# A change to a kernel

A Trainium2 kernel in raw Bass. Each change is traced through the code before it is run; then its result is given, and at the end why.

## The inputs

From the reference program:

~~~python
kernel_name = 'mk_adaln_d1_jaxref_r8_610ca8'
~~~

The reference program's inputs, by name, type and shape:

~~~text
L0_attn_hidden_states: float32 [1, 1024, 512]
L0_attn_scales_q: float32 [4, 4096]
L0_attn_scales_k: float32 [4, 1024]
L0_attn_scales_v: float32 [4, 1024]
L0_attn_scales_o: float32 [32, 512]
L0_attn_qw_q: int32 [512, 4096]
L0_attn_qw_k: int32 [512, 1024]
L0_attn_qw_v: int32 [512, 1024]
L0_attn_qw_o: int32 [4096, 512]
L0_ffn_W_gate: float16 [1792, 512]
L0_ffn_W_up: float16 [1792, 512]
L0_ffn_W_down: float16 [512, 1792]
L0_c: float32 [1, 512]
L0_wmod: float32 [512, 3072]
~~~

## The kernel

This version passes the check below. Parts that the changes do not touch are left out, as marked.

~~~python
from contextlib import ExitStack
import concourse.bass as bass
from concourse import mybir
ALU = mybir.AluOpType
ACT = mybir.ActivationFunctionType
AX = mybir.AxisListType
F32 = mybir.dt.float32
F32R = mybir.dt.float32r
BF16 = mybir.dt.bfloat16
F16 = mybir.dt.float16
I32 = mybir.dt.int32
P = 128
S, H = 1024, 512
NH, NKV, HD = 32, 8, 128
HPG = NH // NKV
M = 1792
KT = H // P
ST = S // P
QB = 512
NB = S // QB
TPB = QB // P
UNITS = NB * HPG
TILES = UNITS * TPB
JOBS = 2 + 2 * HPG
JWK, JWV, JWQ, JWO = 0, 1, 2, 2 + HPG
SCALE = float(HD) ** -0.5
# ... lines 27 to 30 left out
def f32(ap):
    return ap.bitcast(F32)
# ... lines 33 to 35 left out
    def sbuf(self, name, shape, dt=F32):
        return self.ctx.enter_context(self.nc.sbuf_tensor(name, shape, dt))
    def psum(self, name, shape, dt=F32):
        return self.ctx.enter_context(self.nc.psum_tensor(name, shape, dt))
    def sem(self, name):
        return self.ctx.enter_context(self.nc.semaphore(name))
def normalise_phase(nc, tag, x_dram, x_sb, wmod_dram, c_dram, ident, hT_hi, hT_lo):
    ctx = ExitStack()
    with ctx:
        al = Allocator(nc, ctx)
        sbuf, psum, sem = al.sbuf, al.psum, (lambda n: al.sem(tag + n))
# ... lines 47 to 74 left out
        def _(dve):
# ... lines 76 to 95 left out
            dve.tensor_scalar(scale1[:, :], ps_mod[:, KT:2 * KT], 1.0, None, ALU.add).then_inc(mod_copied, 1)
            for n in range(NB * KT):
# ... lines 98 to 100 left out
                dve.tensor_tensor(hT_lo[:, kt, c], z[:, n % 2, :], f32(hT_hi[:, kt, c]),
                                  ALU.subtract).then_inc(lo_done, 1)
        @block.scalar
        def _(act):
            for b in range(NB):
                half = slice(b * TPB, (b + 1) * TPB)
                act.wait_ge(var_done, b + 1)
                act.activation(std[:, half], std[:, half], ACT.Sqrt).then_inc(std_done, 1)
# ... lines 109 to 111 left out
            for n in range(NB * KT):
                b, kt = n // KT, n % KT
# ... lines 114 to 116 left out
                act.activation(z[:, n % 2, :], ps_t[:, n % 2, :], ACT.Identity, bias=mod[:, kt:kt + 1],
                               scale=scale1[:, kt:kt + 1]).then_inc(modulated, 1)
                act.wait_ge(modulated, n + 1)
                act.copy(hT_hi[:, kt, b * QB:(b + 1) * QB], z[:, n % 2, :]).then_inc(hi_done, 1)
        @block.tensor
        def _(pe):
            pe.wait_ge(silu_done, 1)
            for j in range(2 * KT):
                for kt in range(KT):
                    mm = pe.matmul(ps_mod[:, j:j + 1], wmod[:, kt, j * P:(j + 1) * P], c_silu[:, kt:kt + 1],
                                   start=(kt == 0), stop=(kt == KT - 1))
            mm.then_inc(mod_ready, 1)
            for n in range(NB * KT):
                b, kt = n // KT, n % KT
# ... lines 131 to 134 left out
                for t in range(TPB):
                    mm = pe.transpose(ps_t[:, n % 2, t * P:(t + 1) * P], xn[:, b * TPB + t, kt * P:(kt + 1) * P],
                                      ident[:, :])
                mm.then_inc(turned, 1)
def chunks_of(n):
    b, t = n // (HPG * TPB), n % TPB
    first = n if b == 0 else HPG * TPB + 2 * (n - HPG * TPB)
    width = b * TPB + t + 1
    return [(first + k, TPB * k, min(TPB, width - TPB * k)) for k in range(b + 1)]
CHUNKS = HPG * TPB * 3
def attention_phase(nc, hT_hi, hT_lo, acc, ident, identb, maskb, wjobs, sjobs, cos_dram, sin_dram, r_scratch):
    ctx = ExitStack()
    with ctx:
        al = Allocator(nc, ctx)
        sbuf, psum, sem = al.sbuf, al.psum, al.sem
        cosT, sinT = sbuf("cosT", [P, S]), sbuf("sinT", [P, S])
        kT_hi, kT_lo = sbuf("kT_hi", [P, S], F32R), sbuf("kT_lo", [P, S], F32R)
        v_hi, v_lo = sbuf("v_hi", [P, ST, HD], F32R), sbuf("v_lo", [P, ST, HD], F32R)
        wk_hi, wk_lo = sbuf("wk_hi", [P, KT, HD], F32R), sbuf("wk_lo", [P, KT, HD], F32R)
        wv_hi, wv_lo = sbuf("wv_hi", [P, KT, HD], F32R), sbuf("wv_lo", [P, KT, HD], F32R)
        wq_hi = [sbuf(f"wq_hi{h}", [P, KT, HD], F32R) for h in range(HPG)]
        wq_lo = [sbuf(f"wq_lo{h}", [P, KT, HD], F32R) for h in range(HPG)]
        wo_hi = [sbuf(f"wo_hi{h}", [P, H], F32R) for h in range(HPG)]
        wo_lo = [sbuf(f"wo_lo{h}", [P, H], F32R) for h in range(HPG)]
# ... lines 159 to 167 stand in the diff
        r_spread = sbuf("r_spread", [P, 2, QB])
        neg_max = sbuf("neg_max", [P, 2])
        row_sum = sbuf("row_sum", [P, 2, TPB])
        row_recip = sbuf("row_recip", [P, 2, TPB])
# ... lines 172 to 178 stand in the diff
            sem(n) for n in ("k_proj", "k_swapped", "k_cos", "k_sin", "k_roped", "k_hi_done", "k_lo_done"))
        v_proj, v_copied, v_turned, v_hi_done, v_lo_done = (
            sem(n) for n in ("v_proj", "v_copied", "v_turned", "v_hi_done", "v_lo_done"))
        q_proj, q_swapped, q_cos, q_sin, q_roped, q_hi_done, q_lo_done = (
            sem(n) for n in ("q_proj", "q_swapped", "q_cos", "q_sin", "q_roped", "q_hi_done", "q_lo_done"))
        scores_ready, max_ready, probs_ready = sem("scores_ready"), sem("max_ready"), sem("probs_ready")
        turn_ready, turn_hi, turn_lo = sem("turn_ready"), sem("turn_hi"), sem("turn_lo")
        recip_ready, r_stored, r_loaded = sem("recip_ready"), sem("r_stored"), sem("r_loaded")
        ctx_ready, ctx_scaled, ctx_hi_done, ctx_lo_done = (
# ... lines 188 to 204 stand in the diff
            elif k == JWV:
                hi, lo = wv_hi, wv_lo
            elif k < JWO:
                hi, lo = wq_hi[k - JWQ], wq_lo[k - JWQ]
# ... lines 209 to 444 stand in the diff
                out = SCORES[n % 2]
                if t == 0:
# ... lines 447 to 455 stand in the diff
                for c0 in range(0, width, 512):
# ... lines 457 to 471 stand in the diff
                    mm.then_inc(turn_ready, 1)
            def times_v(g, u, side):
# ... lines 474 to 480 stand in the diff
                for j in range(tiles):
                    at = j + TPB * (1 - b)
                    pe.matmul(CTX[:, c], v_hi[:, j, :], pT_hi[:, at, c], start=(j == 0), stop=False)
                    pe.matmul(CTX[:, c], v_hi[:, j, :], pT_lo[:, at, c], start=False, stop=False)
                    mm = pe.matmul(CTX[:, c], v_lo[:, j, :], pT_hi[:, at, c], start=False, stop=(j == tiles - 1))
                if side == 1:
                    mm.then_inc(ctx_ready, 1)
            def project_out(tt, out):
                q = slice(tt * P, (tt + 1) * P)
                for h in range(HPG):
                    pe.matmul(out, ctx_hi[:, h, q], wo_hi[h][:, :], start=(h == 0), stop=False)
# ... lines 492 to 536 stand in the diff
    with ctx:
        al = Allocator(nc, ctx)
        xin = al.sbuf(tag + "xin", [P, ST, H])
        x_loaded, scaled, added = al.sem(tag + "x_loaded"), al.sem(tag + "scaled"), al.sem(tag + "added")
        block = ctx.enter_context(nc.Block())
        @block.sync
        def _(sp):
            sp.dma_start(xin[:, :, :], x_dram.rearrange("(t p) n -> p t n", p=P)).then_inc(x_loaded, 16)
        @block.vector
        def _(dve):
            for i in range(ST):
                dve.tensor_tensor(acc[:, i, :], acc[:, i, :], gate, ALU.mult).then_inc(scaled, 1)
                if i == 0:
                    dve.wait_ge(x_loaded, 16)
                dve.wait_ge(scaled, i + 1)
                dve.tensor_tensor(acc[:, i, :], acc[:, i, :], xin[:, i, :], ALU.add).then_inc(added, 1)
            dve.wait_ge(added, ST)
def gate_phase(nc, gates, wga_dram, wgb_dram, c_dram):
    ctx = ExitStack()
    with ctx:
# ... lines 557 to 561 left out
        loaded, silu_done, ready, step = (al.sem("g_" + n) for n in ("loaded", "silu_done", "ready", "step"))
        block = ctx.enter_context(nc.Block())
        @block.sync
        def _(sp):
            sp.dma_start(c_col[:, :], c_dram).then_inc(loaded, 16)
            for i, w in enumerate((wga_dram, wgb_dram)):
                sp.dma_start(wgate[:, :, i * H:(i + 1) * H], w.rearrange("(t p) n -> p t n", p=P)).then_inc(loaded, 16)
        @block.scalar
        def _(act):
# ... lines 571 to 573 left out
        def _(pe):
            pe.wait_ge(silu_done, 1)
            for i in range(2):
                for kt in range(KT):
                    mm = pe.matmul(ps_g[:, i, :], c_silu[:, kt:kt + 1].to_broadcast([P, P]),
                                   wgate[:, kt, i * H:(i + 1) * H], start=(kt == 0), stop=(kt == KT - 1))
            mm.then_inc(ready, 1)
        @block.vector
        def _(dve):
            dve.wait_ge(ready, 1)
            dve.tensor_scalar(sign[:, :, :], ps_g[:, :, :], 0.0, 2.0, ALU.is_ge, ALU.mult).then_inc(step, 1)
            dve.tensor_scalar(mag[:, :, :], ps_g[:, :, :], -1.0, None, ALU.mult).then_inc(step, 1)
# ... lines 586 to 590 left out
            dve.scalar_tensor_tensor(out=gates[:, :, :], in0=sign[:, :, :], scalar=-1.0, in1=mag[:, :, :],
                                     op0=ALU.add, op1=ALU.mult).then_inc(step, 1)
            dve.wait_ge(step, 5)
def ffn_phase(nc, hT_hi, hT_lo, x, gate, ffn_dram, out_dram):
    ctx = ExitStack()
    with ctx:
        al = Allocator(nc, ctx)
        sbuf, psum, sem = al.sbuf, al.psum, (lambda n: al.sem("ffn_" + n))
# ... lines 599 to 605 left out
        ps = psum("ffn_ps", [P, 8, 512])
# ... lines 607 to 612 left out
        def over_steps(eng, body, first=0, after=None):
# ... lines 614 to 628 left out
            def body(b, i, s):
                if isinstance(i, int):
                    if b == NB - 1:
                        return
                    i_next = 0
                else:
                    i_next = i + 1
                sp.wait_ge(down_cast, b * MT + i * 2 + s + 1)
                sp.dma_start(raw[:, s, :], ffn_dram[i_next * 2 + s]).then_inc(loaded[s], 16)
# ... lines 638 to 645 left out
            def body(b, i, s):
                m = b * MT + i * 2 + s
                act.wait_ge(gate_up, m + 1)
                act.activation(gated[:, s, :], ps[:, 2 * s, :], ACT.Silu).then_inc(silued, 1)
                act.wait_ge(product, m + 1)
                act.copy(mid_hi[s][:, :], mid[:, s, :]).then_inc(hi_done, 1)
# ... lines 652 to 659 left out
            def body(b, i, s):
                m = b * MT + i * 2 + s
                end = isinstance(i, int) and i == PAIRS - 1 and b == NB - 1
                dve.wait_ge(silued, m + 1)
                dve.tensor_tensor(mid[:, s, :], gated[:, s, :], ps[:, 2 * s + 1, :], ALU.mult).then_inc(product, 1)
                if not end:
                    cast_gu(b * PAIRS + i + 2, s)
                if not (end and s == 1):
                    if not (isinstance(m, int) and m == 0):
                        dve.wait_ge(down, m)
                    cast_down(1 - s)
                dve.wait_ge(hi_done, m + 1)
                dve.tensor_tensor(mid_lo[s][:, :], mid[:, s, :], f32(mid_hi[s][:, :]), ALU.subtract).then_inc(lo_done, 1)
# ... lines 673 to 684 left out
        def _(pe):
            def project(b, i, s):
# ... lines 687 to 697 left out
                mm.then_inc(gate_up, 1)
            def project_down(m, s, first=False, last=False):
# ... lines 700 to 704 left out
                mm.then_inc(down, 1)
            def body(b, i, s):
                project(b, i, s)
                m = b * MT + i * 2 + s
                if isinstance(i, int) and i == 0 and s == 0:
                    return
                first = isinstance(i, int) and i == 0
                if first and b:
                    pe.wait_ge(added, b * TPB)
                project_down(m - 1, 1 - s, first=first)
# ... lines 715 to 717 left out
def build(nc, x, wmod, c, wjobs, sjobs, ffn, cos, sin, ident_dram, masks_dram, r_scratch, out):
    ctx = ExitStack()
    with ctx:
        al = Allocator(nc, ctx)
        hT_hi, hT_lo = al.sbuf("hT_hi", [P, KT, S], F32R), al.sbuf("hT_lo", [P, KT, S], F32R)
        acc = al.sbuf("acc", [P, ST, H])
        ident = al.sbuf("ident", [P, P])
        masks = al.sbuf("masks", [P, 2, P], BF16)
        consts_loaded = al.sem("consts_loaded")
        with nc.Block() as block:
            @block.sync
            def _(sp):
                sp.dma_start(ident[:, :], ident_dram).then_inc(consts_loaded, 16)
                sp.dma_start(masks[:, :, :], masks_dram).then_inc(consts_loaded, 16)
                sp.wait_ge(consts_loaded, 32)
# ... lines 733 to 739 left out
def kernel(L0_attn_hidden_states, L0_attn_scales_q, L0_attn_scales_k, L0_attn_scales_v, L0_attn_scales_o,
# ... lines 741 to 747 left out
    def scale_by_head(s, heads):
        return s.reshape(KT, heads, HD).transpose(1, 0, 2).reshape(heads, H)
    def jobs(k, v, q, o):
        return np.ascontiguousarray(np.concatenate(
            [k[:, None], v[:, None], q.reshape(NKV, HPG, *q.shape[1:]), o.reshape(NKV, HPG, *o.shape[1:])], axis=1))
    def array(a):
        return np.asarray(a)
    wjobs = jobs(by_head(array(L0_attn_qw_k), NKV), by_head(array(L0_attn_qw_v), NKV),
                 by_head(array(L0_attn_qw_q), NH), array(L0_attn_qw_o).reshape(NH, HD, H))
    sjobs = jobs(scale_by_head(array(L0_attn_scales_k), NKV), scale_by_head(array(L0_attn_scales_v), NKV),
                 scale_by_head(array(L0_attn_scales_q), NH), array(L0_attn_scales_o))
    def ffn_side(w):
        return w.reshape(MT, P, KT, P).transpose(0, 3, 2, 1).reshape(MT, P, H)
# ... lines 761 to 768 stand in the diff
    masks = np.zeros((P, 2, P), bf16)
    masks[:, 0] = np.eye(P)
    masks[:, 1] = np.triu(np.full((P, P), 1e37), 1)
    arrays = {"x": array(L0_attn_hidden_states)[0], "wmod": array(L0_wmod), "c": np.ascontiguousarray(array(L0_c).reshape(KT, P).T), "wjobs": wjobs,
              "sjobs": sjobs, "ffn": ffn, "cos": cos, "sin": sin, "ident": np.eye(P, dtype=np.float32), "masks": masks}
    nc = bacc.Bacc("TRN2", target_bir_lowering=False, num_devices=1)
    aps = {n: nc.dram_tensor("in_" + n, a.shape, mybir.dt.from_np(a.dtype), kind="ExternalInput").ap()
           for n, a in arrays.items()}
    r_scratch = nc.dram_tensor("r_scratch", (2, QB), F32, kind="Internal").ap()
    out = nc.dram_tensor("out", (S, H), F32, kind="ExternalOutput").ap()
    build(nc, aps["x"], aps["wmod"], aps["c"], aps["wjobs"], aps["sjobs"], aps["ffn"], aps["cos"], aps["sin"],
          aps["ident"], aps["masks"], r_scratch, out)
    r = run_bass_kernel_spmd(nc, [{"in_" + n: a for n, a in arrays.items()}], core_ids=[0])
    return r.results[0]["out"].reshape(1, S, H)
~~~

## The check

Each version is built for the chip and then run in the instruction-level simulator with its race detector on. The run must end, and the outputs must be finite and agree with the reference within bounds. A version can fail by a data race, a semaphore race, a deadlock, NaN or inf, wrong values, a read of memory that it has not written, or a refusal by the build. The simulator fills memory that was never written with NaN and refuses most reads of bytes that still belong to an earlier tile. The race detector takes semaphore waits and drains, with what follows from them, as order. Queue order serves between TensorE's matmuls and transposes, except in the row-tile case below; on another engine it does not order a compute instruction's write after an earlier compute instruction's read, whatever the distance. It also counts as data races, when nothing orders them, two engines on one PSUM bank and 32-partition quadrant, reads included; two matmuls from different row tiles of one tiling mode into one bank and quadrant; and two Pool instructions in which different Q7 cores both read or both write the same 16 partitions, the cores being counted from each operand's start partition. A wait on an engine's compute instruction covers its earlier compute instructions. Most reads of SBUF or PSUM bytes last written under another tensor's name are refused, padding included.

## Change 1, to the kernel above

~~~diff
--- before.py
+++ after.py
@@ -159,9 +159,12 @@
         w_int, w_scale = sbuf("w_int", [P, 2, H], I32), sbuf("w_scale", [P, 2, H])
         w_full = sbuf("w_full", [P, 2, H])
         qT_hi, qT_lo = sbuf("qT_hi", [P, 2, QB], F32R), sbuf("qT_lo", [P, 2, QB], F32R)
-        swapped, roped, sined = sbuf("swapped", [P, QB]), sbuf("roped", [P, QB]), sbuf("sined", [P, QB])
+        swapped, roped = sbuf("swapped", [P, QB]), sbuf("roped", [P, QB])
+        cosed, sined = sbuf("cosed", [P, QB]), sbuf("sined", [P, QB])
         probs = sbuf("probs", [P, 2, S])
         vT = probs[:, 0, :]
+        roped_k = probs[:, 1, :].rearrange("p (a n) -> p a n", a=NB)
+        sined_k = sbuf("sined_k", [P, QB])
         pT_hi, pT_lo = sbuf("pT_hi", [P, ST, QB], F32R), sbuf("pT_lo", [P, ST, QB], F32R)
         ctx_hi, ctx_lo = sbuf("ctx_hi", [P, HPG, QB], F32R), sbuf("ctx_lo", [P, HPG, QB], F32R)
         ctx_full = sbuf("ctx_full", [P, QB])
@@ -172,7 +175,7 @@
         ps = psum("ps", [P, 8, 512])
         SCORES = [ps[:, 0:2, :].rearrange("p a n -> p (a n)"), ps[:, 2:4, :].rearrange("p a n -> p (a n)")]
         TURN, CTX, PROJ = [ps[:, 4, :], ps[:, 5, :]], ps[:, 6, :], ps[:, 7, :]
-        tables_loaded, zeroed = sem("tables_loaded"), sem("zeroed")
+        tables_loaded = sem("tables_loaded")
         w_loaded = [sem("w_loaded0"), sem("w_loaded1")]
         w_dequant, w_hi_done, w_lo_done = sem("w_dequant"), sem("w_hi_done"), sem("w_lo_done")
         k_proj, k_swapped, k_cos, k_sin, k_roped, k_hi_done, k_lo_done = (
@@ -188,17 +191,42 @@
             sem(n) for n in ("ctx_ready", "ctx_scaled", "ctx_hi_done", "ctx_lo_done"))
         out_ready, out_added = sem("out_ready"), sem("out_added")
         block = ctx.enter_context(nc.Block())
-        def over_groups(eng, body, before=None):
-            if before is not None:
-                before()
-            with eng.Fori(0, NKV - 1) as g:
-                body(g, False)
-            body(NKV - 1, True)
-        def jobs_in(u, last):
-            if u < HPG:
-                return [(JWO + u, False)]
-            todo = {HPG: [JWK, JWV], HPG + 1: [JWQ], HPG + 2: [JWQ + 1], HPG + 3: [JWQ + 2, JWQ + 3]}[u]
-            return [] if last else [(k, True) for k in todo]
+        OUT_AT = (HPG + 1, 0)
+        OUT_SLOTS = ((0, 1), (0, 2), (1, 0), (1, 1))
+        def over_groups(eng, body):
+            body(0, True, False)
+            with eng.Fori(1, NKV - 1) as g:
+                body(g, False, False)
+            body(NKV - 1, False, True)
+        JOBS_IN = ([], [], [JWO], [JWO + 1, JWO + 2], [JWO + 3, JWQ], [JWK, JWQ + 1], [JWV, JWQ + 2], [JWQ + 3])
+        AHEAD = JWO
+        def jobs_in(g, u, last):
+            before = sum(len(x) for x in JOBS_IN[:u])
+            jobs = []
+            for i, k in enumerate(JOBS_IN[u]):
+                if k >= JWO:
+                    jobs.append((g, k, AHEAD + g * JOBS + before + i, (before + i) % 2))
+                elif not last:
+                    jobs.append((g + 1, k, AHEAD + g * JOBS + before + i, (before + i) % 2))
+            return jobs
+        def all_jobs(g, last):
+            return [j for u in range(UNITS) for j in jobs_in(g, u, last)]
+        def out_tile(g, u, t, first):
+            for b, start in enumerate(OUT_AT):
+                if (u - start, t) in OUT_SLOTS and not (b == 1 and first):
+                    i = OUT_SLOTS.index((u - start, t))
+                    return b, i, g * ST + i - (TPB if b == 1 else 0)
+            return None
+        def q_quarters(u, t, last):
+            if last and u + 2 >= UNITS:
+                return []
+            if u in OUT_AT:
+                return {3: [0, 1, 2, 3]}.get(t, [])
+            if u - 1 in OUT_AT:
+                return {2: [0, 1], 3: [2, 3]}.get(t, [])
+            return {1: [0], 2: [1, 2], 3: [3]}.get(t, [])
+        def ctx_split_slot(u):
+            return (u + 2, 2) if u == HPG else (u + 2, 0)
         def w_parts(k):
             if k == JWK:
                 hi, lo = wk_hi, wk_lo
@@ -209,236 +237,285 @@
             else:
                 return wo_hi[k - JWO][:, :], wo_lo[k - JWO][:, :]
             return hi[:, :, :].rearrange("p t n -> p (t n)"), lo[:, :, :].rearrange("p t n -> p (t n)")
+        def turned_parts(n, j0, nj):
+            b, t = n // (HPG * TPB), n % TPB
+            at = j0 + TPB * (1 - b)
+            return pT_hi[:, at:at + nj, t * P:(t + 1) * P], pT_lo[:, at:at + nj, t * P:(t + 1) * P]
+        def chunk(bank, nj):
+            return TURN[bank][:, 0:nj * P].rearrange("p (j q) -> p j q", q=P)
+        KEYS, VALUES = [ps[:, 0, :], ps[:, 1, :]], [ps[:, 2, :], ps[:, 3, :]]
+        VTURN = ps[:, 4:6, :].rearrange("p a n -> p (a n)")
         @block.sync
         def _(sp):
-            def load_job(g, k):
-                slot = k % 2
+            def load_job(g, k, slot):
                 sp.dma_start(w_int[:, slot, :], wjobs[g, k]).then_inc(w_loaded[slot], 16)
                 sp.dma_start(w_scale[:, slot, :], sjobs[g, k].partition_broadcast(P)).then_inc(w_loaded[slot], 16)
-            def before():
-                load_job(0, 0)
-                load_job(0, 1)
-                sp.dma_start(cosT[:, :], cos_dram).then_inc(tables_loaded, 16)
-                sp.dma_start(sinT[:, :], sin_dram).then_inc(tables_loaded, 16)
-                for k in range(2, JWO + 2):
-                    sp.wait_ge(w_dequant, k - 1)
-                    load_job(0, k)
-            def spread_recip(g, u):
+            def spread_recip(g, u, loads):
                 sp.wait_ge(recip_ready, g * UNITS + u + 1)
                 sp.dma_start(r_scratch[u % 2].rearrange("(t p) -> p t", p=P), row_recip[:, u % 2, :],
                              allow_slow_non_contiguous=True).then_inc(r_stored, 16)
+                for job in loads:
+                    load_job(*job)
                 sp.wait_ge(r_stored, (g * UNITS + u + 1) * 16)
                 sp.dma_start(r_spread[:, u % 2, :], r_scratch[u % 2].partition_broadcast(P)).then_inc(r_loaded, 16)
-            def body(g, last):
+            for k in range(AHEAD):
+                if k >= 2:
+                    sp.wait_ge(w_dequant, k - 1)
+                load_job(0, k, k % 2)
+                if k == 1:
+                    sp.dma_start(cosT[:, :], cos_dram).then_inc(tables_loaded, 16)
+                    sp.dma_start(sinT[:, :], sin_dram).then_inc(tables_loaded, 16)
+            for g, k, number, slot in all_jobs(0, False)[:2]:
+                sp.wait_ge(w_dequant, number - 1)
+                load_job(g, k, slot)
+            def body(g, first, last):
+                jobs = [(x[0], x[1]) for x in all_jobs(g, last)[2:]]
+                if not last:
+                    jobs += [(g + 1, JWO), (g + 1, JWO + 1)]
                 for u in range(UNITS):
-                    if u:
-                        spread_recip(g, u - 1)
-                    for k, nxt in jobs_in(u, last):
-                        ahead = k + 2 + JOBS * nxt
-                        if last and ahead >= JOBS:
-                            continue
-                        sp.wait_ge(w_dequant, (g + nxt) * JOBS + k + 1)
-                        load_job(g + ahead // JOBS, ahead % JOBS)
-                spread_recip(g, UNITS - 1)
-            over_groups(sp, body, before)
+                    done = jobs_in(g, u, last)
+                    loads = [(*jobs.pop(0), x[3]) for x in done if jobs]
+                    spread_recip(g, u, loads)
+            over_groups(sp, body)
         @block.gpsimd
         def _(pool):
             pool.memset(f32(pT_hi[:, 5, 0:P]), 0.0)
             pool.memset(f32(pT_lo[:, 5, 0:P]), 0.0)
             pool.memset(f32(pT_hi[:, 7, 2 * P:3 * P]), 0.0)
-            pool.memset(f32(pT_lo[:, 7, 2 * P:3 * P]), 0.0).then_inc(zeroed, 1)
+            pool.memset(f32(pT_lo[:, 7, 2 * P:3 * P]), 0.0).then_inc(ctx_lo_done, 1)
+            def w_lo(number, k, slot):
+                hi, lo = w_parts(k)
+                pool.wait_ge(w_hi_done, number + 1)
+                pool.tensor_tensor(lo, w_full[:, slot, :], f32(hi), ALU.subtract).then_inc(w_lo_done, 1)
+            def q_add(unit):
+                pool.wait_ge(q_sin, unit + 1)
+                pool.tensor_tensor(roped[:, :], cosed[:, :], sined[:, :], ALU.add).then_inc(q_roped, 1)
+            def ctx_lo_part(g, u):
+                pool.wait_ge(ctx_hi_done, g * UNITS + u + 1)
+                pool.tensor_tensor(ctx_lo[:, u % HPG, :], ctx_full[:, :], f32(ctx_hi[:, u % HPG, :]),
+                                   ALU.subtract).then_inc(ctx_lo_done, 1)
+            for k in range(AHEAD):
+                w_lo(k, k, k % 2)
+            q_add(0)
+            def body(g, first, last):
+                for u in range(UNITS):
+                    if not (last and u == UNITS - 1):
+                        if not (isinstance(g, int) and g == 0 and u == 0):
+                            pool.wait_ge(q_lo_done, g * UNITS + u + 1)
+                        else:
+                            pool.wait_ge(q_lo_done, 1)
+                        q_add(g * UNITS + u + 1)
+                    for t in (0, 2):
+                        for w in range(UNITS):
+                            if ctx_split_slot(w) == (u, t):
+                                ctx_lo_part(g, w)
+                        if t == 0:
+                            for _, k, number, slot in jobs_in(g, u, last):
+                                w_lo(number, k, slot)
+                ctx_lo_part(g, UNITS - 2)
+                ctx_lo_part(g, UNITS - 1)
+            over_groups(pool, body)
         @block.scalar
         def _(act):
-            def w_hi(count, k):
-                act.wait_ge(w_dequant, count)
-                act.copy(w_parts(k)[0], w_full[:, k % 2, :]).then_inc(w_hi_done, 1)
+            def w_hi(number, k, slot):
+                act.wait_ge(w_dequant, number + 1)
+                act.copy(w_parts(k)[0], w_full[:, slot, :]).then_inc(w_hi_done, 1)
             def swap_halves(src):
                 act.copy(swapped[0:64, :], src[64:128, :])
                 return act.copy(swapped[64:128, :], src[0:64, :])
-            def q_hi(g, u):
-                act.wait_ge(q_roped, g * UNITS + u + 1)
+            def q_swap(unit, src):
+                act.wait_ge(q_proj, unit + 1)
+                swap_halves(src).then_inc(q_swapped, 1)
+            def q_hi(unit, u):
+                act.wait_ge(q_roped, unit + 1)
                 act.copy(qT_hi[:, u % 2, :], roped[:, :]).then_inc(q_hi_done, 1)
-            def q_swap(g, u, src):
-                act.wait_ge(q_proj, g * UNITS + u + 1)
-                swap_halves(src).then_inc(q_swapped, 1)
             def turn(g, n):
                 for c, j0, nj in chunks_of(n):
-                    b, t = n // (HPG * TPB), n % TPB
-                    j0 += TPB * (1 - b)
                     act.wait_ge(turn_ready, g * CHUNKS + c + 1)
-                    act.copy(pT_hi[:, j0:j0 + nj, t * P:(t + 1) * P],
-                             TURN[c % 2][:, 0:nj * P].rearrange("p (j q) -> p j q", q=P)).then_inc(turn_hi, 1)
-            def ctx_part(g, u):
+                    act.copy(turned_parts(n, j0, nj)[0], chunk(c % 2, nj)).then_inc(turn_hi, 1)
+            def ctx_hi_part(g, u):
                 act.wait_ge(ctx_scaled, g * UNITS + u + 1)
+                if u == HPG:
+                    act.wait_ge(out_ready, g * ST + TPB)
                 act.copy(ctx_hi[:, u % HPG, :], ctx_full[:, :]).then_inc(ctx_hi_done, 1)
-            def before():
-                for k in range(JWO):
-                    w_hi(k + 1, k)
-            def body(g, last):
-                for half in range(NB):
-                    act.wait_ge(k_proj, g * NB + half + 1)
-                    if half:
-                        act.wait_ge(k_sin, g * NB + half)
-                    swap_halves(TURN[half]).then_inc(k_swapped, 1)
-                    act.wait_ge(v_proj, g * NB + half + 1)
-                    act.copy(vT[:, half * QB:(half + 1) * QB], (CTX, PROJ)[half]).then_inc(v_copied, 1)
-                    act.wait_ge(k_roped, g * NB + half + 1)
-                    act.copy(kT_hi[:, half * QB:(half + 1) * QB], roped[:, :]).then_inc(k_hi_done, 1)
-                q_swap(g, 0, SCORES[0][:, 0:QB])
+            def k_swap(g, half):
+                act.wait_ge(k_proj, g * NB + half + 1)
+                if half:
+                    act.wait_ge(k_sin, g * NB + half)
+                swap_halves(KEYS[half]).then_inc(k_swapped, 1)
+            def k_hi(g, half):
+                act.wait_ge(k_roped, g * NB + half + 1)
+                act.copy(kT_hi[:, half * QB:(half + 1) * QB], roped_k[:, half, :]).then_inc(k_hi_done, 1)
+            def v_copy(g, half):
+                act.wait_ge(v_proj, g * NB + half + 1)
+                act.copy(vT[:, half * QB:(half + 1) * QB], VALUES[half]).then_inc(v_copied, 1)
+            def v_hi_part(g):
                 act.wait_ge(v_turned, g + 1)
-                act.copy(v_hi[:, :, :].rearrange("p t d -> p (t d)"), SCORES[1]).then_inc(v_hi_done, 1)
-                q_hi(g, 0)
+                act.copy(v_hi[:, :, :].rearrange("p t d -> p (t d)"), VTURN).then_inc(v_hi_done, 1)
+            for k in range(AHEAD):
+                w_hi(k, k, k % 2)
+            k_swap(0, 0)
+            k_hi(0, 0)
+            k_swap(0, 1)
+            k_hi(0, 1)
+            v_copy(0, 0)
+            v_copy(0, 1)
+            q_swap(0, CTX)
+            v_hi_part(0)
+            q_hi(0, 0)
+            def body(g, first, last):
                 for n in range(TILES):
                     u, t = n // TPB, n % TPB
-                    b = u // HPG
-                    width = (b * TPB + t + 1) * P
-                    jobs = jobs_in(u, last)
+                    width = (u // HPG * TPB + t + 1) * P
                     act.wait_ge(max_ready, g * TILES + n + 1)
                     act.activation(probs[:, n % 2, 0:width], SCORES[n % 2][:, 0:width], ACT.Exp,
                                    bias=neg_max[:, n % 2:n % 2 + 1], scale=-1.0,
                                    accum_out=row_sum[:, u % 2, t:t + 1]).then_inc(probs_ready, 1)
+                    more = not (last and u == UNITS - 1)
+                    if t == 0 and more:
+                        q_swap(g * UNITS + u + 1, PROJ)
+                    for w in range(UNITS):
+                        if ctx_split_slot(w) == (u, t):
+                            ctx_hi_part(g, w)
+                    if t == 1 and more:
+                        q_hi(g * UNITS + u + 1, u + 1)
+                    jobs = jobs_in(g, u, last)
+                    if 2 <= t < 2 + len(jobs):
+                        _, k, number, slot = jobs[t - 2]
+                        w_hi(number, k, slot)
                     if n:
                         turn(g, n - 1)
-                    if t == 1 and u + 1 < UNITS:
-                        q_swap(g, u + 1, PROJ)
-                    if t == 2 and u + 1 < UNITS:
-                        q_hi(g, u + 1)
-                    if t == 3 and u:
-                        ctx_part(g, u - 1)
-                    if 1 <= t <= len(jobs):
-                        k, nxt = jobs[t - 1]
-                        w_hi((g + nxt) * JOBS + k + 1, k)
+                ctx_hi_part(g, UNITS - 2)
+                if not last:
+                    k_swap(g + 1, 0)
+                    k_swap(g + 1, 1)
+                    k_hi(g + 1, 0)
+                    k_hi(g + 1, 1)
                 turn(g, TILES - 1)
-                ctx_part(g, UNITS - 1)
-            over_groups(act, body, before)
+                if not last:
+                    v_copy(g + 1, 0)
+                    v_copy(g + 1, 1)
+                ctx_hi_part(g, UNITS - 1)
+                if not last:
+                    v_hi_part(g + 1)
+            over_groups(act, body)
         @block.vector
         def _(dve):
-            def dequant(g, k):
-                slot = k % 2
-                dve.wait_ge(w_loaded[slot], (g * (JOBS // 2) + k // 2 + 1) * 32)
-                if not (isinstance(g, int) and g == 0 and k < 2):
-                    dve.wait_ge(w_lo_done, g * JOBS + k - 1)
+            def dequant(g, k, number, slot, count):
+                dve.wait_ge(w_loaded[slot], count * 32)
+                if not (isinstance(number, int) and number < 2):
+                    dve.wait_ge(w_lo_done, number - 1)
                 dve.scalar_tensor_tensor(out=w_full[:, slot, :], in0=w_int[:, slot, :], scalar=-ZERO,
                                          in1=w_scale[:, slot, :], op0=ALU.add, op1=ALU.mult).then_inc(w_dequant, 1)
-            def w_lo(count, k):
-                hi, lo = w_parts(k)
-                dve.wait_ge(w_hi_done, count)
-                dve.tensor_tensor(lo, w_full[:, k % 2, :], f32(hi), ALU.subtract).then_inc(w_lo_done, 1)
-            def rope(src, cols, factor, i, swap_done, cos_done, sin_done, rope_done, roped_read):
-                c = slice(cols * QB, (cols + 1) * QB)
-                dve.wait_ge(roped_read[0], roped_read[1])
-                dve.wait_ge(swap_done, i)
-                dve.scalar_tensor_tensor(out=roped[:, :], in0=src, scalar=factor, in1=cosT[:, c],
-                                         op0=ALU.mult, op1=ALU.mult).then_inc(cos_done, 1)
-                dve.scalar_tensor_tensor(out=sined[:, :], in0=swapped[:, :], scalar=factor, in1=sinT[:, c],
-                                         op0=ALU.mult, op1=ALU.mult).then_inc(sin_done, 1)
-                dve.wait_ge(sin_done, i)
-                dve.wait_ge(cos_done, i)
-                dve.tensor_tensor(roped[:, :], roped[:, :], sined[:, :], ALU.add).then_inc(rope_done, 1)
-            def q_rope(g, u, src):
-                dve.wait_ge(q_proj, g * UNITS + u + 1)
-                done = (q_lo_done, g * UNITS + u) if u else (k_lo_done, (g + 1) * NB)
-                rope(src, u // HPG, -SCALE, g * UNITS + u + 1, q_swapped, q_cos, q_sin, q_roped, done)
-            def q_lo(g, u):
-                dve.wait_ge(q_hi_done, g * UNITS + u + 1)
+            def q_rope(unit, u, src, first=False):
+                c = slice(u // HPG * QB, (u // HPG + 1) * QB)
+                dve.wait_ge(q_swapped, unit + 1)
+                if not first:
+                    dve.wait_ge(q_roped, unit)
+                dve.scalar_tensor_tensor(out=cosed[:, :], in0=src, scalar=-SCALE, in1=cosT[:, c],
+                                         op0=ALU.mult, op1=ALU.mult).then_inc(q_cos, 1)
+                dve.scalar_tensor_tensor(out=sined[:, :], in0=swapped[:, :], scalar=-SCALE, in1=sinT[:, c],
+                                         op0=ALU.mult, op1=ALU.mult).then_inc(q_sin, 1)
+            def q_lo_part(unit, u):
+                dve.wait_ge(q_hi_done, unit + 1)
                 dve.tensor_tensor(qT_lo[:, u % 2, :], roped[:, :], f32(qT_hi[:, u % 2, :]),
                                   ALU.subtract).then_inc(q_lo_done, 1)
+            def k_rope(g, half):
+                c = slice(half * QB, (half + 1) * QB)
+                i = g * NB + half + 1
+                dve.wait_ge(k_swapped, i)
+                dve.tensor_tensor(roped_k[:, half, :], KEYS[half], cosT[:, c], ALU.mult).then_inc(k_cos, 1)
+                dve.tensor_tensor(sined_k[:, :], swapped[:, :], sinT[:, c], ALU.mult).then_inc(k_sin, 1)
+                dve.wait_ge(k_cos, i)
+                dve.wait_ge(k_sin, i)
+                dve.tensor_tensor(roped_k[:, half, :], roped_k[:, half, :], sined_k[:, :], ALU.add).then_inc(k_roped, 1)
+                dve.wait_ge(k_roped, i)
+            def k_lo_part(g, half):
+                c = slice(half * QB, (half + 1) * QB)
+                dve.wait_ge(k_hi_done, g * NB + half + 1)
+                dve.tensor_tensor(kT_lo[:, c], roped_k[:, half, :], f32(kT_hi[:, c]), ALU.subtract).then_inc(k_lo_done, 1)
+            def v_lo_part(g):
+                dve.wait_ge(v_hi_done, g + 1)
+                dve.tensor_tensor(v_lo[:, :, :].rearrange("p t d -> p (t d)"), VTURN,
+                                  f32(v_hi[:, :, :].rearrange("p t d -> p (t d)")), ALU.subtract).then_inc(v_lo_done, 1)
             def turn(g, n):
                 for c, j0, nj in chunks_of(n):
-                    b, t = n // (HPG * TPB), n % TPB
-                    j0 += TPB * (1 - b)
+                    hi, lo = turned_parts(n, j0, nj)
                     dve.wait_ge(turn_hi, g * CHUNKS + c + 1)
-                    dve.tensor_tensor(pT_lo[:, j0:j0 + nj, t * P:(t + 1) * P],
-                                      TURN[c % 2][:, 0:nj * P].rearrange("p (j q) -> p j q", q=P),
-                                      f32(pT_hi[:, j0:j0 + nj, t * P:(t + 1) * P]), ALU.subtract)\
-                        .then_inc(turn_lo, 1)
+                    dve.tensor_tensor(lo, chunk(c % 2, nj), f32(hi), ALU.subtract).then_inc(turn_lo, 1)
             def recip(g, u):
                 dve.wait_ge(probs_ready, g * TILES + (u + 1) * TPB)
                 dve.reciprocal(row_recip[:, u % 2, :], row_sum[:, u % 2, :]).then_inc(recip_ready, 1)
             def ctx_scale(g, u):
                 dve.wait_ge(ctx_ready, g * UNITS + u + 1)
                 dve.wait_ge(r_loaded, (g * UNITS + u + 1) * 16)
+                dve.wait_ge(ctx_lo_done, g * UNITS + u + 1)
                 dve.tensor_tensor(ctx_full[:, :], CTX, r_spread[:, u % 2, :], ALU.mult).then_inc(ctx_scaled, 1)
-            def ctx_part(g, u):
-                dve.wait_ge(ctx_hi_done, g * UNITS + u + 1)
-                dve.tensor_tensor(ctx_lo[:, u % HPG, :], ctx_full[:, :], f32(ctx_hi[:, u % HPG, :]),
-                                  ALU.subtract).then_inc(ctx_lo_done, 1)
-            def out_add(g, i, src):
-                dve.wait_ge(out_ready, g * ST + i + 1)
-                dve.tensor_tensor(acc[:, i, :], src, acc[:, i, :], ALU.add).then_inc(out_added, 1)
-            def before():
-                dve.memset(acc[:, :, :], 0.0).then_inc(out_added, 1)
-                dve.wait_ge(out_added, 1)
-                dequant(0, 0)
-                for k in range(JWO):
-                    if k + 1 < JWO:
-                        dequant(0, k + 1)
-                    w_lo(k + 1, k)
-                dve.wait_ge(tables_loaded, 32)
-            def body(g, last):
-                for half in range(NB):
-                    dve.wait_ge(k_proj, g * NB + half + 1)
-                    if half:
-                        done = (k_lo_done, g * NB + half)
-                    else:
-                        done = (w_lo_done, g * JOBS + JWO)
-                    rope(TURN[half], half, 1.0, g * NB + half + 1, k_swapped, k_cos, k_sin, k_roped, done)
-                    dve.wait_ge(k_hi_done, g * NB + half + 1)
-                    c = slice(half * QB, (half + 1) * QB)
-                    dve.tensor_tensor(kT_lo[:, c], roped[:, :], f32(kT_hi[:, c]), ALU.subtract).then_inc(k_lo_done, 1)
-                q_rope(g, 0, SCORES[0][:, 0:QB])
-                dve.wait_ge(v_hi_done, g + 1)
-                dve.tensor_tensor(v_lo[:, :, :].rearrange("p t d -> p (t d)"), SCORES[1],
-                                  f32(v_hi[:, :, :].rearrange("p t d -> p (t d)")),
-                                  ALU.subtract).then_inc(v_lo_done, 1)
-                q_lo(g, 0)
+            def out_add(number, tile, src):
+                dve.wait_ge(out_ready, number + 1)
+                dve.tensor_tensor(acc[:, tile, :], src, acc[:, tile, :], ALU.add).then_inc(out_added, 1)
+            dve.memset(acc[:, :, :], 0.0).then_inc(out_added, 1)
+            dve.wait_ge(out_added, 1)
+            for k in range(AHEAD):
+                dequant(0, k, k, k % 2, k // 2 + 1)
+            dve.wait_ge(tables_loaded, 32)
+            for half in range(NB):
+                k_rope(0, half)
+                k_lo_part(0, half)
+            q_rope(0, 0, CTX, first=True)
+            v_lo_part(0)
+            q_lo_part(0, 0)
+            def body(g, first, last):
+                pending = None
                 for n in range(TILES):
                     u, t = n // TPB, n % TPB
-                    b = u // HPG
-                    width = (b * TPB + t + 1) * P
-                    jobs = jobs_in(u, last)
+                    width = (u // HPG * TPB + t + 1) * P
+                    more = not (last and u == UNITS - 1)
+                    if t == 0 and u:
+                        recip(g, u - 1)
                     dve.wait_ge(scores_ready, g * TILES + n + 1)
                     dve.tensor_reduce(neg_max[:, n % 2:n % 2 + 1], SCORES[n % 2][:, 0:width], AX.X,
                                       ALU.min).then_inc(max_ready, 1)
+                    if pending is not None:
+                        b, i, number = pending
+                        out_add(number, b * TPB + i, PROJ)
+                    pending = out_tile(g, u, t, first)
+                    if t == 0 and more:
+                        q_rope(g * UNITS + u + 1, (u + 1) % UNITS, PROJ)
+                    if t == 2 and more:
+                        q_lo_part(g * UNITS + u + 1, u + 1)
+                    jobs = jobs_in(g, u, last)
+                    if 1 <= t < 1 + len(jobs):
+                        gj, k, number, slot = jobs[t - 1]
+                        before = sum(len(x) for x in JOBS_IN[:u]) + t - 1
+                        dequant(gj, k, number, slot, AHEAD // 2 + g * (JOBS // 2) + before // 2 + 1)
+                    if t == 3 and u:
+                        ctx_scale(g, u - 1)
                     if n:
                         turn(g, n - 1)
-                    if t == 0 and u:
-                        recip(g, u - 1)
-                    if u == HPG + 1 and t == 0:
-                        for i in range(TPB):
-                            out_add(g, i, (CTX, PROJ)[i % 2])
-                    if t == 1 and u + 1 < UNITS:
-                        q_rope(g, u + 1, PROJ)
-                    if t == 2 and u + 1 < UNITS:
-                        q_lo(g, u + 1)
-                    if t == 2 and u:
-                        ctx_scale(g, u - 1)
-                    if t == 3 and u:
-                        ctx_part(g, u - 1)
-                    if t < len(jobs):
-                        dequant(g + jobs[t][1], jobs[t][0])
-                    if 2 <= t < 2 + len(jobs):
-                        k, nxt = jobs[t - 2]
-                        w_lo((g + nxt) * JOBS + k + 1, k)
+                recip(g, UNITS - 1)
+                if not last:
+                    k_rope(g + 1, 0)
+                    k_rope(g + 1, 1)
+                    k_lo_part(g + 1, 0)
+                    k_lo_part(g + 1, 1)
                 turn(g, TILES - 1)
-                recip(g, UNITS - 1)
                 ctx_scale(g, UNITS - 1)
-                ctx_part(g, UNITS - 1)
-                for i in range(TPB):
-                    out_add(g, TPB + i, ps[:, i, :])
-            over_groups(dve, body, before)
+                if not last:
+                    v_lo_part(g + 1)
+                else:
+                    for i in range(TPB):
+                        out_add(NKV * ST - TPB + i, TPB + i, ps[:, i, :])
+            over_groups(dve, body)
         @block.tensor
         def _(pe):
-            def projected(out, w_hi, w_lo, b):
+            def projected(out, w_hi, w_lo, b, tiles=range(KT)):
                 c = slice(b * QB, (b + 1) * QB)
-                for kt in range(KT):
+                for kt in tiles:
                     pe.matmul(out, w_hi[:, kt, :], hT_hi[:, kt, c], start=(kt == 0), stop=False)
                     pe.matmul(out, w_hi[:, kt, :], hT_lo[:, kt, c], start=False, stop=False)
                     mm = pe.matmul(out, w_lo[:, kt, :], hT_hi[:, kt, c], start=False, stop=(kt == KT - 1))
                 return mm
-            def project_q(g, u, out):
-                h = u % HPG
-                projected(out, wq_hi[h], wq_lo[h], u // HPG).then_inc(q_proj, 1)
             def scores(g, n):
                 u, t = n // TPB, n % TPB
                 i = (u // HPG) * TPB + t
@@ -447,9 +524,7 @@
                     pe.wait_ge(q_lo_done, g * UNITS + u + 1)
                 if n == 0:
                     pe.wait_ge(k_lo_done, (g + 1) * NB)
-                elif n == 1:
-                    pe.wait_ge(v_lo_done, g + 1)
-                else:
+                elif n >= 2:
                     pe.wait_ge(probs_ready, g * TILES + n - 1)
                 width = (i + 1) * P
                 q = slice(t * P, (t + 1) * P)
@@ -457,15 +532,15 @@
                     c = slice(c0, c0 + max(NSMALL, min(512, width - c0)))
                     pe.matmul(out[:, c], qT_hi[:, u % 2, q], kT_hi[:, c], start=True, stop=False)
                     pe.matmul(out[:, c], qT_hi[:, u % 2, q], kT_lo[:, c], start=False, stop=False)
-                    diagonal = c0 + 512 >= width
-                    mm = pe.matmul(out[:, c], qT_lo[:, u % 2, q], kT_hi[:, c], start=False, stop=not diagonal)
-                mm = pe.matmul(out[:, i * P:(i + 1) * P], identb[:, :], maskb[:, :], start=False, stop=True)
-                mm.then_inc(scores_ready, 1)
+                    pe.matmul(out[:, c], qT_lo[:, u % 2, q], kT_hi[:, c], start=False, stop=(c0 + 512 < width))
+                pe.matmul(out[:, i * P:(i + 1) * P], identb, maskb, start=False, stop=True).then_inc(scores_ready, 1)
             def turn(g, n):
                 pe.wait_ge(probs_ready, g * TILES + n + 1)
                 for c, j0, nj in chunks_of(n):
                     if c >= 2:
                         pe.wait_ge(turn_lo, g * CHUNKS + c - 1)
+                    else:
+                        pe.wait_ge(v_lo_done, g + 1)
                     for j in range(nj):
                         mm = pe.transpose(TURN[c % 2][:, j * P:(j + 1) * P],
                                           probs[:, n % 2, (j0 + j) * P:(j0 + j + 1) * P], ident[:, :])
@@ -474,7 +549,7 @@
                 b = u // HPG
                 last_chunk = chunks_of(u * TPB + 2 * side + 1)[-1][0]
                 pe.wait_ge(turn_lo, g * CHUNKS + last_chunk + 1)
-                if side == 0 and u:
+                if side == 0 and not (isinstance(g, int) and g == 0 and u == 0):
                     pe.wait_ge(ctx_scaled, g * UNITS + u)
                 c = slice(side * 2 * P, (side + 1) * 2 * P)
                 tiles = b * TPB + 2 * side + 2
@@ -492,45 +567,81 @@
                     pe.matmul(out, ctx_hi[:, h, q], wo_lo[h][:, :], start=False, stop=False)
                     mm = pe.matmul(out, ctx_lo[:, h, q], wo_hi[h][:, :], start=False, stop=(h == HPG - 1))
                 mm.then_inc(out_ready, 1)
-            def body(g, last):
-                pe.wait_ge(w_lo_done, g * JOBS + JWO)
+            def keys(g):
                 for half in range(NB):
-                    projected(TURN[half], wk_hi, wk_lo, half).then_inc(k_proj, 1)
+                    projected(KEYS[half], wk_hi, wk_lo, half).then_inc(k_proj, 1)
+            def values(g):
                 for half in range(NB):
-                    projected((CTX, PROJ)[half], wv_hi, wv_lo, half).then_inc(v_proj, 1)
-                pe.wait_ge(out_added, g * ST + 1)
-                project_q(g, 0, SCORES[0][:, 0:QB])
+                    projected(VALUES[half], wv_hi, wv_lo, half).then_inc(v_proj, 1)
+            def turn_values(g):
                 pe.wait_ge(v_copied, (g + 1) * NB)
                 for j in range(ST):
-                    mm = pe.transpose(SCORES[1][:, j * P:(j + 1) * P], vT[:, j * P:(j + 1) * P], ident[:, :])
+                    mm = pe.transpose(VTURN[:, j * P:(j + 1) * P], vT[:, j * P:(j + 1) * P], ident[:, :])
                 mm.then_inc(v_turned, 1)
-                scores(g, 0)
+            pe.wait_ge(ctx_lo_done, 1)
+            pe.wait_ge(w_lo_done, 1)
+            keys(0)
+            pe.wait_ge(w_lo_done, 2)
+            values(0)
+            pe.wait_ge(w_lo_done, 3)
+            projected(CTX, wq_hi[0], wq_lo[0], 0).then_inc(q_proj, 1)
+            pe.wait_ge(w_lo_done, 4)
+            projected(PROJ, wq_hi[1], wq_lo[1], 0).then_inc(q_proj, 1)
+            turn_values(0)
+            pe.wait_ge(w_lo_done, AHEAD)
+            scores(0, 0)
+            def body(g, first, last):
                 for n in range(TILES):
                     u, t = n // TPB, n % TPB
                     if n + 1 < TILES:
                         scores(g, n + 1)
-                    if u == HPG and t == 3:
-                        pe.wait_ge(ctx_lo_done, g * UNITS + HPG)
-                        project_out(0, CTX)
-                        project_out(1, PROJ)
-                    if u == HPG + 1 and t == 0:
-                        pe.wait_ge(out_added, g * ST + 2)
-                        project_out(2, CTX)
-                        pe.wait_ge(out_added, g * ST + 3)
-                        project_out(3, PROJ)
-                    if t == 0 and u + 1 < UNITS:
-                        if u == HPG + 1:
-                            pe.wait_ge(out_added, g * ST + 1 + TPB)
-                        project_q(g, u + 1, PROJ)
+                    elif not last:
+                        pe.wait_ge(probs_ready, g * TILES + n)
+                        keys(g + 1)
                     if u and t < 2:
                         times_v(g, u - 1, t)
+                    tile = out_tile(g, u, t, first)
+                    if tile is not None:
+                        b, i, number = tile
+                        if i == 0:
+                            pe.wait_ge(ctx_lo_done, 1 + (g * UNITS + HPG if b == 0 else g * UNITS))
+                            pe.wait_ge(q_cos, g * UNITS + u + 2)
+                        elif i == 2:
+                            pe.wait_ge(q_cos, g * UNITS + u + 2)
+                        else:
+                            pe.wait_ge(out_added, 1 + number)
+                        project_out(i, PROJ)
+                    quarters = q_quarters(u, t, last)
+                    if quarters:
+                        if quarters[0] == 0:
+                            w = (u + 2) % UNITS
+                            behind = [x for x in range(u * TPB, n) if out_tile(g, x // TPB, x % TPB, first)]
+                            if behind:
+                                x = behind[-1]
+                                pe.wait_ge(out_added, 2 + out_tile(g, x // TPB, x % TPB, first)[2])
+                            else:
+                                pe.wait_ge(q_cos, g * UNITS + u + 2)
+                            if u + 2 >= UNITS:
+                                k = JWQ + w % HPG
+                                number = [x[2] for x in all_jobs(g, last) if x[1] == k][0]
+                                pe.wait_ge(w_lo_done, number + 1)
+                        mm = projected(PROJ, wq_hi[w % HPG], wq_lo[w % HPG], w // HPG, quarters)
+                        if quarters[-1] == KT - 1:
+                            mm.then_inc(q_proj, 1)
                     turn(g, n)
+                if not last:
+                    pe.wait_ge(probs_ready, (g + 1) * TILES)
+                    values(g + 1)
                 times_v(g, UNITS - 1, 0)
                 times_v(g, UNITS - 1, 1)
-                pe.wait_ge(ctx_lo_done, (g + 1) * UNITS)
-                for i in range(TPB):
-                    project_out(i, ps[:, i, :])
-            pe.wait_ge(zeroed, 1)
+                if not last:
+                    pe.wait_ge(turn_lo, (g + 1) * CHUNKS)
+                    turn_values(g + 1)
+                    scores(g + 1, 0)
+                else:
+                    pe.wait_ge(ctx_lo_done, 1 + NKV * UNITS)
+                    for i in range(TPB):
+                        project_out(i, ps[:, i, :])
             over_groups(pe, body)
 def residual_phase(nc, tag, acc, gate, x_dram):
     ctx = ExitStack()
@@ -761,8 +872,8 @@
     ffn = np.ascontiguousarray(np.concatenate(
         [ffn_side(array(L0_ffn_W_gate)), ffn_side(array(L0_ffn_W_up)),
          array(L0_ffn_W_down).T.reshape(MT, P, H)], axis=2))
-    inv_freq = (np.float32(1.0) / np.float32(10000.0) ** (np.arange(0, HD, 2, dtype=np.float32) / np.float32(HD)))
-    angle = np.arange(S, dtype=np.float32)[:, None] * inv_freq.astype(np.float32)
+    inv_freq = np.float32(1.0) / (10000.0 ** (np.arange(0, HD, 2) / HD)).astype(np.float32)
+    angle = (np.arange(S, dtype=np.float32)[:, None] * inv_freq).astype(np.float64)
     cos = np.ascontiguousarray(np.concatenate([np.cos(angle), np.cos(angle)], axis=1).T.astype(np.float32))
     sin = np.ascontiguousarray(np.concatenate([-np.sin(angle), np.sin(angle)], axis=1).T.astype(np.float32))
     bf16 = mybir.dt.np(BF16)
~~~

### Trace

Step 1. The hunks in order.
- Buffers: `roped` and `sined` gain a companion `cosed`. `roped_k` is a view of `probs[:, 1, :]` split into NB = 2 halves of 512. `sined_k` is a new [P, 512] tensor. `vT` stays `probs[:, 0, :]`.
- Semaphores: `zeroed` goes, and its role moves to `ctx_lo_done`.
- Helpers: `over_groups` peels group 0, and `jobs_in`, `out_tile`, `q_quarters` and `ctx_split_slot` are new. KEYS are banks 0 and 1, VALUES banks 2 and 3, VTURN banks 4 and 5.
- SP: weight loads follow `recip_ready`.
- Pool: takes weight-low, q add and ctx-low work.
- ACT, DVE, PE: the next group's key and value work moves into the tail of the current group.
- `scores` passes `identb` and `maskb` unsliced. Host code rebuilds the rope tables in other precision.

Step 2. Weight queue. AHEAD = 6 and JOBS = 10, so group 0 numbers its jobs 6 to 15, with slot `(before + i) % 2`, which equals the number's parity. `dequant` waits `w_lo_done` at `number - 1`, so job 6 waits for 5, which means job 4, the previous user of slot 0, is finished. The load count is `AHEAD // 2 + g * 5 + before // 2 + 1`: for job 6 it is 3 + 0 + 0 + 1 = 4, the fourth load of slot 0 (0, 2, 4, 6). On SP, job 8 is loaded in unit 2 after `recip_ready` 3, and that recip comes on DVE after job 6's dequant. The chain holds.

Step 3. The q path. Does `swapped` get overwritten while `q_sin` reads it? ACT's `q_swap` of unit 2 comes after its own `q_hi` of unit 1, which waits `q_roped` 2; Pool increments that only after `q_sin` 2. It is ordered. `cosed` and `sined` are rewritten after `dve.wait_ge(q_roped, unit)`. `roped` is rewritten by Pool after `q_lo_done`, and `q_lo_part` itself waits for `q_hi_done`. Pool operands are all SBUF, so the rule that GpSimd cannot reach PSUM is kept.

Step 4. PROJ, bank 7. In group 0 at n = 3, `q_quarters(0, 3)` gives all four quarters. `behind` is empty because `first` suppresses the tiles, so PE waits `q_cos` 2. DVE issues that at n = 0 in `q_rope(1, ...)`, after `q_swapped` 2, so both readers of the bank are done and no cycle appears. With out tiles, `out_added` at 1 + number covers the previous add, the leading 1 being the memset.

Step 5. PSUM at the group boundary. `keys(g + 1)` runs at n = 31 after `probs_ready` g*32 + 31, so tile 30's exp out of banks 0 and 1 is finished. `values(g + 1)` waits `(g + 1) * TILES`, so banks 2 and 3 are free. `turn_values` waits for every `turn_lo`, so banks 4 and 5 are free. `scores(g + 1, 0)` waits `k_lo_done` (g + 2)*NB, which follows the KEYS reads. The banks are ordered.

Step 6. The aliased `roped_k`. Its bytes are those of `probs` slot 1, under the same tensor name, so the naming rule is not touched. At the start, `k_rope(0, half)` writes before any exp. ACT's exp of tile 1 waits `max_ready` 2, which DVE increments after both `k_lo_part` calls, and these waited for `k_hi_done`. So the first trip is safe.

Step 7. The boundary, group 0 to group 1. Tile 31 is odd, so ACT writes `probs[:, n % 2, 0:width]` into slot 1, with width (4 + 3 + 1) * 128 = 1024: the whole slot. Who reads it last? PE, in `turn(g, 31)`: `pe.transpose(TURN[c % 2][...], probs[:, n % 2, (j0 + j) * P:...], ident[:, :])`. `chunks_of(31)` has two chunks of four, so columns 0 to 1023 are all read.

PE's order at n = 31 is: wait `probs_ready` 31, `keys(1)` with two `k_proj` increments (to 4), the last q quarter into PROJ, then `turn(0, 31)`. So `k_proj` 3 is signalled before the transposes of slot 1.

Step 8. Who waits for those transposes before writing slot 1? DVE after the loop runs `recip(0, 7)`, which waits `probs_ready` 32, then `k_rope(1, 0)`. Its waits are `dve.wait_ge(k_swapped, 3)` and nothing else before
`dve.tensor_tensor(roped_k[:, half, :], KEYS[half], cosT[:, c], ALU.mult)`,
a write of `probs[:, 1, 0:512]`. `k_swapped` 3 comes from ACT's `k_swap(1, 0)`, which follows `turn(0, 30)` and `ctx_hi_part(0, 6)` and waits `k_proj` 3.

Could an indirect wait reach PE's `turn(0, 31)`? Its increments are `turn_ready` for chunks `CHUNKS - 2` and `CHUNKS - 1`. ACT waits on them only in `turn(g, TILES - 1)`, placed after both `k_swap` and both `k_hi` calls. DVE's own `turn(g, TILES - 1)` also comes after `k_rope` and `k_lo_part`. `ctx_hi_part(0, 6)` depends on `ctx_scaled` 7, from DVE at n = 31, which needs `ctx_ready` 7 issued by PE at n = 29. None of these covers a later PE instruction.

So PE's read of `probs[:, 1, 0:512]` in the first chunk and DVE's write of the same bytes are unordered. The half-1 call does the same to columns 512 to 1023, which the second chunk reads. The engines share no queue, and the Trainium skill's overview says they are independent processors ordered only through semaphores.

Step 9. Does waiting inside PE's turn make it worse? Chunk `CHUNKS - 2` waits `turn_lo` for chunk `CHUNKS - 4`, and chunk `CHUNKS - 1` for `CHUNKS - 3`. Those two belong to tile 30, whose `turn` DVE finishes at n = 31 before `recip`. So the transposes are not blocked by the key work, and no deadlock results. They may well finish before the DVE write in time, which leaves the data possibly right; but no wait makes it so.

Step 10. The other half of `probs`. `v_copy(1, ...)` writes slot 0, last read by `turn(0, 30)`. ACT waited tile 30's `turn_ready` in `turn(g, 30)`, and `v_copy` stands after `turn(g, TILES - 1)`. That alias is ordered, unlike slot 1.

Step 11. Remaining places. The initial memsets of `pT` are covered by `pe.wait_ge(ctx_lo_done, 1)` on PE; DVE's first `ctx_scale` waits for 1 too. How `identb` and `maskb` are handed over stands in left-out lines, so their unsliced use cannot be judged. The rope tables are host arithmetic of slightly different rounding, and SBUF growth is two [P, 512] fp32 tensors, 4 KiB per partition, whose total cannot be formed.

Step 12. Weighing. The unordered pair in steps 7 and 8 is present at every group boundary, first at the end of group 0, and the absence of an ordering path does not depend on timing. Wrong values are only a possible consequence and would come later at the output. No deadlock or build refusal was found in the printed lines. The forecast is a data race between DVE's `roped_k` write and PE's transposes of tile 31 in `probs` slot 1.

Verdict before the run: it fails with a data race (chance of passing: 4 in 100).

### Result

The version failed with a data race.

~~~text
RaceCondition: Single-core race (core 0)
WRITE(probs) without proper synchronization with prior op READ(probs) which is PE instruction #823, but this WRITE is only synchronized with PE instructions through #807.
Prior Instruction I-3950 :  PE Matmult wait:S[turn_lo]>=45 out=[dt.float32@ps_set+2048:[[4096, 128], [1, 128]]] in=[dt.float32@ident_set:[[128, 128], [1, 128]], dt.float32@probs_set+1024:[[2048, 128], [1, 128]]] start_tensor_calc=True stop_tensor_calc=True is_transpose=True tile_size=(128, 128) tile_position=(0, 0) 
Current Instruction I-2127 : DVE TensorTensor wait:S[k_swapped]>=3 out=[dt.float32@probs_set+1024:[[2048, 128], [1, 512]]] in=[dt.float32@ps_set:[[4096, 128], [1, 512]], dt.float32@cosT_set:[[1024, 128], [1, 512]]] op=AluOpType.mult  update:S[k_cos]++1
~~~

## Trying a fix

Step 8 found this: PE #823 is the transpose of chunk 46 (`turn_lo` >= 45) reading `probs` slot 1, and I-2127 is `k_rope(1, 0)` behind `k_swapped` >= 3. DVE must wait for all group `turn_ready` counts; one wait covers both halves.

~~~diff
--- before.py
+++ after.py
@@ -496,4 +496,5 @@
                 recip(g, UNITS - 1)
                 if not last:
+                    dve.wait_ge(turn_ready, (g + 1) * CHUNKS)
                     k_rope(g + 1, 0)
                     k_rope(g + 1, 1)
~~~

The count (g + 1) * CHUNKS is reached only after tile 31's last transpose, so both writes of `roped_k` follow it. PE needs only tile 30's `turn_lo` and `probs_ready` to get there, so no cycle arises. Later `turn_ready` increments come from the same PE queue, after those counted. No buffer grows. The remaining risk is another fault at a later group boundary, which this first race hid. Chance of passing: 88 in 100.

The patched version passed the check.

The run confirms that one wait on `turn_ready` removes the reported race and that no other fault then shows in the check; the patched version was not run on a chip. It cures the fault and keeps the change, but gives up the overlap of `k_rope` with tile 31's transposes. "DVE must wait for all" is too strong: half 0 needs chunk 46 only. A separate tensor for `roped_k` would also remove this race, if its 4 KiB per partition fit.

## Why change 1 failed

The deciding rule comes from the check: a write must be ordered after an earlier read on another engine by semaphore waits or drains, with what follows from them. Before the change, keys were roped into the separate `roped`, and that work stood after `turn(g, TILES - 1)` on DVE.

A chip can be harmed: the Trainium skill's overview calls unsynced access to the same memory a real hazard. An early write would put rope products into tile 31's probabilities. How often it lands early was not run.

The trace in hindsight. Steps 7 and 8 decided it, and they hold: PE's slot 1 transposes stand behind `keys(1)`, and no wait on DVE reached them. Step 9 holds too, and the repair rests on it: PE gets through tile 31's chunks without the key work, so DVE can wait there without a deadlock. Step 1 slips in calling `jobs_in` new, where the diff rewrites a helper that was already there; nothing rests on that.

Step 11 left `identb`, `maskb` and the space total open. The patched version keeps those lines and both added tensors, so its pass settles these doubts for the check. No second fault was named.

To carry over. When a scratch buffer becomes a view of one that another engine still reads, and its producer moves ahead of that reader's acknowledgement, follow the waits before the new write back and see that one rests on an increment by the last read or by a later compute instruction or drain of the reading engine. An increment that the reading engine issued earlier does not cover the read.
